# RWKV time and channel mixing followed by grouped top-4 expert routing

A Trainium2 kernel in Tile, and a series of changes to it. Each change is traced through the code, then its result is given.

Sixteen blocks of 512 tokens go through RWKV time mixing and channel mixing, mostly in `period`, which interleaves pieces of neighbouring blocks. For each token the four best of `NE` experts are chosen, and its normalised row in `x3` is scattered by indirect DMA into `xs[g]`, laid out by expert, for three groups of 10, 5 and 1 blocks. `experts` takes tiles of 256 such rows through transpose, two matmuls and a store to `ys[g]`, and `combine` adds the four gated rows of each token to the block's own result. These generators sit in `background` and are stepped by `advance()`, so that their work falls between pieces of the blocks. Tile orders the engines from the tracked accesses, and the slots of the tagged pools bound what is in flight.

## The inputs

The reference program's inputs, by name, type and shape:

~~~text
L0_attn_x: float32 [8, 1024, 256]
L0_attn_ln1_g: float32 [256]
L0_attn_ln1_b: float32 [256]
L0_attn_ln2_g: float32 [256]
L0_attn_ln2_b: float32 [256]
L0_attn_Wr: float32 [256, 256]
L0_attn_Ww: float32 [256, 256]
L0_attn_Wk: float32 [256, 256]
L0_attn_Wv: float32 [256, 256]
L0_attn_Wo: float32 [256, 256]
L0_attn_time_decay: float32 [256]
L0_attn_time_first: float32 [256]
L0_attn_Wkey: float32 [1024, 256]
L0_attn_Wval: float32 [256, 1024]
L0_attn_Wrec: float32 [256, 256]
L0_ffn_expert_sel: float32 [32, 256]
L0_ffn_keys: float32 [32, 256, 128]
L0_ffn_values: float32 [32, 128, 256]
~~~

## The kernel

This version passes the check below.

~~~python
from contextlib import ExitStack
import concourse.bass as bass
import concourse.tile as tile
from concourse import mybir
from concourse._compat import with_exitstack
from concourse.masks import make_identity
F32 = mybir.dt.float32
BF16 = mybir.dt.bfloat16
U32 = mybir.dt.uint32
I32 = mybir.dt.int32
AF = mybir.ActivationFunctionType
ALU = mybir.AluOpType
AX = mybir.AxisListType
PSUM = bass.MemoryType.PSUM
DRAM = bass.MemoryType.DRAM
ET = mybir.EngineType
P = 128
EPS = 1e-5
WKV_EPS = 1e-8
TOP = 4
PAD = 4
TAGS = 8
NOWHERE = float(1 << 20)
RUN = 8
TS = 256
GROUPS = (10, 5, 1)
@with_exitstack
def rwkv_then_routed_experts(
    ctx: ExitStack,
    tc: tile.TileContext,
    x: bass.AP,
    cols: bass.AP,
    w_att: bass.AP,
    w_key: bass.AP,
    w_val: bass.AP,
    w_sel: bass.AP,
    w_exp: bass.AP,
    out: bass.AP,
):
    nc = tc.nc
    B, S, D = x.shape
    F = w_key.shape[-1]
    NE = w_exp.shape[1]
    KC = D // P
    FC = F // P
    TB = 512
    NT = TB // P
    NB = S // TB
    SJ = TS // P
    DX = D + TAGS
    EW = KC * P + D
    const = ctx.enter_context(tc.tile_pool(name="const", bufs=1))
    keep = ctx.enter_context(tc.tile_pool(name="keep", bufs=1))
    p1 = ctx.enter_context(tc.tile_pool(name="p1", bufs=1))
    p2 = ctx.enter_context(tc.tile_pool(name="p2", bufs=2))
    p3 = ctx.enter_context(tc.tile_pool(name="p3", bufs=3))
    p4 = ctx.enter_context(tc.tile_pool(name="p4", bufs=4))
    p6 = ctx.enter_context(tc.tile_pool(name="p6", bufs=6))
    ps_a = ctx.enter_context(tc.tile_pool(name="ps_a", bufs=4, space=PSUM))
    ps_c = ctx.enter_context(tc.tile_pool(name="ps_c", bufs=4, space=PSUM))
    dram = ctx.enter_context(tc.tile_pool(name="dram", bufs=1, space=DRAM))
    blocks = [(b, n) for b in range(B) for n in range(NB)]
    groups, first = [], 0
    for size in GROUPS:
        groups.append(list(range(first, first + size)))
        first += size
    assert first == len(blocks)
    group_of = {i: g for g, members in enumerate(groups) for i in members}
    def load(i):
        b, n = blocks[i]
        xt = p3.tile([P, NT, D], F32, tag="x", name=f"x_{i}")
        nc.sync.dma_start(out=xt, in_=x[b, n * TB : (n + 1) * TB, :].rearrange("(t p) d -> p t d", p=P))
        return xt
    mine = {}
    def fetch_block(i):
        mine[i] = {"x": load(i)}
    fetch_block(0)
    ident = const.tile([P, P], F32, name="ident")
    make_identity(nc, ident)
    nhalf = const.tile([P, NT], F32, name="nhalf")
    nc.gpsimd.memset(nhalf, -0.5)
    csb = const.tile([P, 5, KC], F32, name="csb")
    nc.scalar.dma_start(out=csb, in_=cols)
    att = const.tile([P, 6, KC, D], F32, name="att")
    for m in (1, 2, 3, 0, 4, 5):
        nc.scalar.dma_start(out=att[:, m], in_=w_att[m].rearrange("(c p) e -> p c e", p=P))
    fetch_block(1)
    wkey = const.tile([P, KC, F], F32, name="wkey")
    nc.sync.dma_start(out=wkey, in_=w_key.rearrange("(c p) f -> p c f", p=P))
    wval = const.tile([P, FC, D], F32, name="wval")
    nc.sync.dma_start(out=wval, in_=w_val.rearrange("(c p) d -> p c d", p=P))
    wsel = const.tile([P, KC, NE], F32, name="wsel")
    nc.scalar.dma_start(out=wsel, in_=w_sel.rearrange("(c p) e -> p c e", p=P))
    wexp = const.tile([P, NE, EW], F32, name="wexp")
    def load_experts(part):
        es = slice(part * NE // 4, (part + 1) * NE // 4)
        tc.keep_in_program_order(nc.sync.dma_start(out=wexp[:, es], in_=w_exp[:, es]))
    W_R, W_W, W_K, W_V, W_O, W_REC = range(6)
    edec = const.tile([P, KC], F32, name="edec")
    nc.scalar.activation(edec, csb[:, 4, :], AF.Exp)
    ones = const.tile([P, P], BF16, name="ones")
    nc.gpsimd.memset(ones, 1.0)
    before = const.tile([P, P], BF16, name="before")
    nc.gpsimd.affine_select(
        before, ones, pattern=[[1, P]], compare_op=ALU.is_gt, fill=0.0, base=0, channel_multiplier=-1
    )
    region1, xs, ys, n_tiles, regions = [], [], [], [], []
    for g, members in enumerate(groups):
        gt = len(members) * TB
        r = const.tile([P, NE], F32, name=f"region1_{g}")
        nc.gpsimd.iota(
            r,
            pattern=[[gt + TS, NE]],
            base=TS + 1,
            channel_multiplier=0,
            allow_small_or_imprecise_dtypes=True,
        )
        region1.append(r)
        n_tiles.append(gt * TOP // TS + NE // 2)
        regions.append(NE * (gt + TS))
        xs.append(dram.tile([regions[g] + TS, DX], F32, name=f"xs_{g}"))
        ys.append(dram.tile([gt * TOP, D], F32, name=f"ys_{g}"))
    tile_no = const.tile([P, 1], F32, name="tile_no")
    nc.gpsimd.iota(
        tile_no, pattern=[[0, 1]], base=0, channel_multiplier=1, allow_small_or_imprecise_dtypes=True
    )
    place = const.tile([P, NT], F32, name="place")
    nc.gpsimd.iota(
        place,
        pattern=[[TOP * P, NT]],
        base=0,
        channel_multiplier=TOP,
        allow_small_or_imprecise_dtypes=True,
    )
    acc_d = [dram.tile([TB, D], F32, name=f"acc_{i}") for i in range(len(blocks))]
    def apart(kind, g, ins):
        key = f"{kind}_{g}"
        tc.declare_no_dep(ins.ins, group=key, reason="the rows are disjoint")
        tc.add_to_no_dep_group(key, ins.ins)
    def clear(g):
        zeros = p2.tile([P, DX], F32, tag="g", name=f"zeros_{g}")
        nc.gpsimd.memset(zeros, 0.0)
        nc.gpsimd.memset(zeros[:, D : D + 1], NOWHERE)
        front_rows = xs[g][: regions[g], :].rearrange("(e r) d -> e r d", e=NE)[:, :TS, :]
        fills = []
        for j in range(SJ):
            fills.append(
                nc.sync.dma_start(
                    out=front_rows[:, j * P : (j + 1) * P, :].rearrange("e p d -> p e d"),
                    in_=zeros[:, None, :].to_broadcast([P, NE, DX]),
                )
            )
            fills.append(
                nc.sync.dma_start(
                    out=xs[g][regions[g] + j * P : regions[g] + (j + 1) * P, :], in_=zeros
                )
            )
        for fill in fills:
            apart("scatter", g, fill)
    def moments(src, i, k):
        mv = p2.tile([P, NT, 2], F32, tag="mv", name=f"mv_{i}_{k}")
        for t in range(NT):
            st = p3.tile([P, 6], F32, tag="st", name=f"st_{i}_{k}_{t}")
            nc.vector.bn_stats(st, src[:, t, :])
            nc.vector.bn_aggr(mv[:, t, :], st)
        return mv
    def rsqrt(var, i, k):
        ve = p2.tile([P, NT], F32, tag="ve", name=f"ve_{i}_{k}")
        if i < 2 and k in "abc":
            nc.gpsimd.tensor_scalar(ve, var, EPS, None, ALU.add)
            rs = p2.tile([P, NT], F32, tag=f"rs_{k}", name=f"rs_{i}_{k}")
            nc.gpsimd.tensor_tensor(rs, ve, nhalf, ALU.pow)
            return rs
        nc.vector.tensor_scalar(ve, var, EPS, None, ALU.add)
        bits = p2.tile([P, NT], I32, tag="bits", name=f"bits_{i}_{k}")
        nc.vector.tensor_scalar(bits, ve.bitcast(I32), 1, None, ALU.logical_shift_right)
        rs = p2.tile([P, NT], F32, tag=f"rs_{k}", name=f"rs_{i}_{k}")
        nc.vector.tensor_scalar(rs.bitcast(I32), bits, -1.0, float(0x5F3759DF), ALU.mult, ALU.add)
        step = p2.tile([P, NT], F32, tag="step", name=f"step_{i}_{k}")
        for _ in range(3):
            nc.vector.tensor_tensor(step, ve, rs, ALU.mult)
            nc.vector.scalar_tensor_tensor(step, step, -0.5, rs, ALU.mult, ALU.mult)
            nc.vector.scalar_tensor_tensor(rs, step, 1.5, rs, ALU.add, ALU.mult)
        return rs
    def norm(src, dst, i, k):
        mv = moments(src, i, k)
        rs = rsqrt(mv[:, :, 1], i, k)
        for t in range(NT):
            nc.vector.tensor_scalar(
                dst[:, t, :], src[:, t, :], mv[:, t, 0:1], rs[:, t : t + 1], ALU.subtract, ALU.mult
            )
        return mv, rs
    def transposed(src, c, i, k):
        ps = ps_a.tile([P, TB], F32, tag="a", name=f"tr_{i}_{k}_{c}")
        for t in range(NT):
            nc.tensor.transpose(ps[:, t * P : (t + 1) * P], src[:, t, c * P : (c + 1) * P], ident)
        return ps
    def project(w, rhs, i, k):
        ps = ps_a.tile([P, TB], F32, tag="a", name=f"pj_{i}_{k}")
        for c in range(KC):
            nc.tensor.matmul(ps, w(c), rhs[:, c, :], start=(c == 0), stop=(c == KC - 1))
        return ps
    counted = {}
    routed = {}
    stores = {g: [] for g in range(len(groups))}
    def norm_a(i):
        m = mine[i]
        xa = p2.tile([P, NT, D], F32, tag="xa", name=f"xa_{i}")
        mv, rs = norm(m["x"], xa, i, "a")
        vb = p2.tile([P, NT], F32, tag="vb", name=f"vb_{i}")
        nc.vector.tensor_tensor(vb, rs, rs, ALU.mult)
        nc.vector.tensor_tensor(vb, vb, mv[:, :, 1], ALU.mult)
        m["xa"] = xa
        m["rb"] = rsqrt(vb, i, "b")
    def norm_b(i):
        m = mine[i]
        xn = p2.tile([P, NT, D], F32, tag="xn", name=f"xn1_{i}")
        for t in range(NT):
            tc.keep_in_program_order(
                nc.scalar.activation(xn[:, t, :], m["xa"][:, t, :], AF.Copy, scale=m["rb"][:, t : t + 1])
            )
        m["xn1"] = xn
    def turn_b(i):
        m = mine[i]
        xT = p3.tile([P, KC, TB], F32, tag="xT", name=f"xT1_{i}")
        for c in range(KC):
            ps = transposed(m["xn1"], c, i, "b")
            nc.scalar.activation(
                xT[:, c, :], ps, AF.Identity, bias=csb[:, 1, c : c + 1], scale=csb[:, 0, c : c + 1]
            )
        m["xT1"] = xT
    def mix_wk(i, c):
        m = mine[i]
        if c == 0:
            m["rw"] = p1.tile([P, KC, TB], F32, tag="rw", name=f"rw_{i}")
            m["tail"] = p2.tile([P, 2, KC], F32, tag="tail", name=f"tail_{i}")
        es = slice(c * P, (c + 1) * P)
        ps = project(lambda k: att[:, W_W, k, es], m["xT1"], i, f"w{c}")
        ek = p2.tile([P, TB], F32, tag="ek", name=f"ek_{i}_{c}")
        nc.scalar.activation(ek, ps, AF.Exp)
        ps = project(lambda k: att[:, W_K, k, es], m["xT1"], i, f"k{c}")
        nc.vector.tensor_tensor(ek, ps, ek, ALU.subtract)
        nc.scalar.activation(ek, ek, AF.Exp)
        m["ek", c] = ek
    def mix_vr(i, c):
        m = mine[i]
        es = slice(c * P, (c + 1) * P)
        ps = project(lambda k: att[:, W_V, k, es], m["xT1"], i, f"v{c}")
        ev = p2.tile([P, TB], F32, tag="ev", name=f"ev_{i}_{c}")
        nc.vector.tensor_tensor(ev, ps, m["ek", c], ALU.mult)
        ps = project(lambda k: att[:, W_R, k, es], m["xT1"], i, f"r{c}")
        nc.scalar.activation(m["rw"][:, c, :], ps, AF.Exp, scale=-1.0)
        m["ev", c] = ev
    def mix_scan(i, c):
        n = blocks[i][1]
        m = mine[i]
        ek, ev, rc, tail = m["ek", c], m["ev", c], m["rw"][:, c, :], m["tail"]
        last = mine[i - 1]["tail"] if n else None
        num0 = last[:, 0, c : c + 1] if n else 0.0
        den0 = last[:, 1, c : c + 1] if n else 0.0
        decay = edec[:, c : c + 1].to_broadcast([P, TB])
        nc.vector.tensor_tensor_scan(ek, decay, ek, den0, ALU.mult, ALU.add)
        nc.vector.tensor_tensor_scan(ev, decay, ev, num0, ALU.mult, ALU.add)
        if n + 1 < NB:
            nc.gpsimd.tensor_copy(tail[:, 0, c : c + 1], ev[:, TB - 1 : TB])
            nc.gpsimd.tensor_copy(tail[:, 1, c : c + 1], ek[:, TB - 1 : TB])
        nc.vector.tensor_scalar(rc, rc, 1.0, None, ALU.add)
        nc.vector.scalar_tensor_tensor(rc, ek, WKV_EPS, rc, ALU.add, ALU.mult)
        nc.vector.reciprocal(rc, rc)
        nc.vector.tensor_tensor(rc, ev, rc, ALU.mult)
    def mix_out(i):
        m = mine[i]
        rw = m["rw"]
        for h in range(NT // 2):
            ps = ps_a.tile([P, 2, D], F32, tag="a", name=f"tm_{i}_{h}")
            for j in range(2):
                t = 2 * h + j
                for c in range(KC):
                    nc.tensor.matmul(
                        ps[:, j, :],
                        rw[:, c, t * P : (t + 1) * P],
                        att[:, W_O, c, :],
                        start=(c == 0),
                        stop=(c == KC - 1),
                    )
            half = m["xa"][:, 2 * h : 2 * h + 2, :]
            nc.vector.tensor_tensor(half, ps, half, ALU.add)
    def scale_shift(src, i, k):
        mv = moments(src, i, k)
        rs = rsqrt(mv[:, :, 1], i, k)
        nb = p2.tile([P, NT], F32, tag=f"nb_{k}", name=f"nb_{i}_{k}")
        nc.vector.scalar_tensor_tensor(nb, mv[:, :, 0], -1.0, rs, ALU.mult, ALU.mult)
        return rs, nb
    def apply(src, dst, rs, nb):
        for t in range(NT):
            tc.keep_in_program_order(
                nc.scalar.activation(
                    dst[:, t, :D], src[:, t, :], AF.Identity, bias=nb[:, t : t + 1], scale=rs[:, t : t + 1]
                )
            )
    def norm_c(i):
        m = mine[i]
        m["c"] = scale_shift(m["xa"], i, "c")
        nc.gpsimd.tensor_tensor(m["x"], m["x"], m["xa"], ALU.add)
    def apply_c(i):
        m = mine[i]
        m["xn2"] = p2.tile([P, NT, D], F32, tag="xn", name=f"xn2_{i}")
        apply(m["xa"], m["xn2"], *m["c"])
    def turn_c(i):
        m = mine[i]
        xT = p3.tile([P, KC, TB], F32, tag="xT", name=f"xT2_{i}")
        for c in range(KC):
            ps = transposed(m["xn2"], c, i, "c")
            nc.scalar.activation(
                xT[:, c, :], ps, AF.Identity, bias=csb[:, 3, c : c + 1], scale=csb[:, 2, c : c + 1]
            )
        m["xT2"] = xT
    def receptance(i):
        m = mine[i]
        xT = m["xT2"]
        m["sg"] = []
        for h in range(NT // 2):
            ps = ps_a.tile([P, 2, D], F32, tag="a", name=f"rec_{i}_{h}")
            for j in range(2):
                t = 2 * h + j
                for c in range(KC):
                    nc.tensor.matmul(
                        ps[:, j, :],
                        xT[:, c, t * P : (t + 1) * P],
                        att[:, W_REC, c, :],
                        start=(c == 0),
                        stop=(c == KC - 1),
                    )
            sg = p2.tile([P, 2, D], F32, tag="sg", name=f"sg_{i}_{h}")
            nc.scalar.activation(sg, ps, AF.Tanh, scale=0.5)
            m["sg"].append(sg)
        m["cm"] = [ps_c.tile([P, 2, D], F32, tag="c", name=f"cm_{i}_{h}") for h in range(NT // 2)]
    def keys_of(i, f):
        m = mine[i]
        ps = project(lambda k: wkey[:, k, f * P : (f + 1) * P], m["xT2"], i, f"f{f}")
        k2 = p3.tile([P, TB], F32, tag="k2", name=f"k2_{i}_{f}")
        nc.scalar.activation(k2, ps, AF.Relu)
        nc.scalar.activation(k2, k2, AF.Square)
        m["k2", f] = k2
    def values_of(i, f):
        m = mine[i]
        k2 = m.pop(("k2", f))
        for t in range(NT):
            nc.tensor.matmul(
                m["cm"][t // 2][:, t % 2, :],
                k2[:, t * P : (t + 1) * P],
                wval[:, f, :],
                start=(f == 0 and t % 2 == 0),
                stop=(f == FC - 1),
                skip_group_check=True,
            )
    def channel(i, f):
        keys_of(i, f)
        if f:
            values_of(i, f - 1)
    def channel_end(i):
        m = mine[i]
        values_of(i, FC - 1)
        for h in range(NT // 2):
            half = m["x"][:, 2 * h : 2 * h + 2, :]
            sg = m["sg"][h]
            nc.vector.scalar_tensor_tensor(sg, sg, 1.0, m["cm"][h], ALU.add, ALU.mult)
            nc.vector.scalar_tensor_tensor(half, sg, 0.5, half, ALU.mult, ALU.add)
        nc.sync.dma_start(out=acc_d[i].rearrange("(t p) d -> p t d", p=P), in_=m["x"])
    def norm_d(i):
        m = mine[i]
        m["d"] = scale_shift(m["x"], i, "d")
    def apply_d(i):
        m = mine[i]
        m["x3"] = p2.tile([P, NT, DX], F32, tag="x3", name=f"x3_{i}")
        apply(m["x"], m["x3"], *m["d"])
    def turn_d(i):
        m = mine[i]
        xT = p3.tile([P, KC, TB], F32, tag="xT", name=f"xT3_{i}")
        for c in range(KC):
            nc.scalar.copy(xT[:, c, :], transposed(m["x3"], c, i, "d"))
        m["xT3"] = xT
    def gates_of(i):
        m = mine[i]
        xT = m["xT3"]
        ps = ps_a.tile([P, NT, NE], F32, tag="a", name=f"lg_{i}")
        for t in range(NT):
            for c in range(KC):
                nc.tensor.matmul(
                    ps[:, t, :],
                    xT[:, c, t * P : (t + 1) * P],
                    wsel[:, c, :],
                    start=(c == 0),
                    stop=(c == KC - 1),
                )
        el = p1.tile([P, NT, NE], F32, tag="el", name=f"el_{i}")
        nc.scalar.activation(el, ps, AF.Exp, scale=-1.0)
        nc.vector.tensor_scalar(el, el, 1.0, None, ALU.add)
        ga = p2.tile([P, NT, NE + PAD], F32, tag="ga", name=f"ga_{i}")
        nc.vector.memset(ga[:, :, NE:], -1.0)
        nc.vector.reciprocal(ga[:, :, :NE], el)
        m8 = p2.tile([P, NT, 8], F32, tag="m8", name=f"m8_{i}")
        rp = p1.tile([P, NT, NE + PAD], F32, tag="rp", name=f"rp_{i}")
        for t in range(NT):
            nc.vector.max(m8[:, t, :], ga[:, t, :])
        nc.vector.memset(m8[:, :, TOP:], -1.0)
        for t in range(NT):
            nc.vector.match_replace(rp[:, t, :], m8[:, t, :], ga[:, t, :], -2.0)
        chosen = p2.tile([P, NT, NE], BF16, tag="chosen", name=f"chosen_{i}")
        nc.vector.tensor_tensor(chosen, ga[:, :, :NE], rp[:, :, :NE], ALU.not_equal)
        m["ga"], m["chosen"] = ga, chosen
    def rows_of(i):
        m = mine[i]
        g = group_of[i]
        chosen = m["chosen"]
        ps = ps_a.tile([P, NT, NE], F32, tag="a", name=f"rank_{i}")
        prior = counted.get(g)
        nc.tensor.matmul(ps, before, chosen, start=True, stop=False, skip_group_check=True)
        for s in range(1, NT):
            nc.tensor.matmul(
                ps[:, s:, :],
                ones,
                chosen[:, : NT - s, :],
                start=False,
                stop=(s == NT - 1 and prior is None),
                skip_group_check=True,
            )
        total = p2.tile([P, NT, NE], BF16, tag="total", name=f"total_{i}")
        if prior is not None:
            nc.tensor.matmul(ps, ones, prior, start=False, stop=True, skip_group_check=True)
        key = p2.tile([P, NT, NE], F32, tag="key", name=f"key_{i}")
        nc.vector.tensor_tensor(key, ps, region1[g][:, None, :].to_broadcast([P, NT, NE]), ALU.add)
        nc.vector.tensor_tensor(key, key, chosen, ALU.mult)
        k8 = p2.tile([P, NT, 8], F32, tag="k8", name=f"k8_{i}")
        for t in range(NT):
            nc.vector.max(k8[:, t, :], key[:, t, :])
        tc.keep_in_program_order(
            nc.vector.tensor_scalar(
                m["x3"][:, :, D], place, float(groups[g].index(i) * TB * TOP), None, ALU.add
            )
        )
        nc.vector.tensor_copy(m["x3"][:, :, D + 1 :], k8[:, :, : TAGS - 1])
        row = p2.tile([P, NT, TOP], U32, tag="row", name=f"row_{i}")
        nc.vector.tensor_scalar(row, k8[:, :, :TOP], -1.0, None, ALU.add)
        chosen_sum = p2.tile([P, NE], F32, tag="csum", name=f"csum_{i}")
        nc.vector.tensor_reduce(chosen_sum, chosen.rearrange("p t e -> p e t"), AX.X, ALU.add)
        if prior is not None:
            nc.vector.tensor_tensor(chosen_sum, chosen_sum, prior[:, 0, :], ALU.add)
        nc.vector.tensor_copy(total, chosen_sum[:, None, :].to_broadcast([P, NT, NE]))
        counted[g] = total
        m["row"], m["key"], m["k8"] = row, key, k8
    waiting = []
    own_names = set()
    def scatter(i):
        waiting.extend((i, t, k) for t in range(NT) for k in range(TOP))
    def behind_others(s):
        own_names.add(s.ins.name)
        for other in reversed(nc.cur_bb.bb.instructions):
            if other.engine == ET.Pool and other.name not in own_names:
                tc.add_manual_dep(
                    s.ins,
                    other.name,
                    mybir.DependencyInfo(mybir.DependencyClass.NoSync, mybir.DependencyReason.DATA),
                    reason="the norms go first",
                )
                return
    def post(count):
        for i, t, k in waiting[:count]:
            m = mine[i]
            g = group_of[i]
            s = nc.gpsimd.indirect_dma_start(
                out=xs[g],
                out_offset=bass.IndirectOffsetOnAxis(ap=m["row"][:, t, k : k + 1], axis=0),
                in_=m["x3"][:, t, :],
                in_offset=None,
            )
            apart("scatter", g, s)
            behind_others(s)
        del waiting[:count]
    def gates_by_row(i):
        m = mine[i]
        eq = p1.tile([P, NT, NE], F32, tag="eq", name=f"eq_{i}")
        gate = keep.tile([P, NT, TOP], F32, name=f"gate_{i}")
        for k in range(TOP):
            nc.vector.tensor_tensor(
                eq, m["key"], m["k8"][:, :, k : k + 1].to_broadcast([P, NT, NE]), ALU.is_equal
            )
            nc.vector.tensor_tensor(eq, eq, m["ga"][:, :, :NE], ALU.mult)
            nc.vector.tensor_reduce(gate[:, :, k], eq, AX.X, ALU.add)
        routed[i] = gate
    tables = {}
    def tile_table(g):
        T = n_tiles[g]
        H = TS // 2
        assert T <= P
        scratch = p2.tile([P, NT * D], F32, tag="xn", name=f"scratch_{g}")
        taken = [0]
        def small(shape, name, dtype=F32):
            size = 1
            for n in shape:
                size *= n
            words = size // 2 if dtype == BF16 else size
            part = scratch[:, taken[0] : taken[0] + words]
            taken[0] += words
            part = part if dtype == F32 else part.bitcast(dtype)
            return part.rearrange("p (a b) -> p a b", a=shape[0]) if len(shape) == 2 else part
        ps = ps_a.tile([P, NE], F32, tag="a", name=f"count_{g}")
        nc.tensor.matmul(ps, ones, counted[g][:, 0, :], start=True, stop=True)
        up = small([NE], "up", I32)
        nc.vector.tensor_scalar(up, ps, float(H - 1), None, ALU.add)
        base = small([NE], "base")
        nc.vector.tensor_tensor(base, ps, region1[g], ALU.add)
        fh_i = small([2, NE], "fhi", I32)
        nc.vector.tensor_scalar(fh_i[:, 0, :], up, 8, None, ALU.logical_shift_right)
        nc.vector.tensor_scalar(fh_i[:, 1, :], up, 7, 1, ALU.logical_shift_right, ALU.bitwise_and)
        fh = small([2, NE], "fh")
        nc.vector.tensor_copy(fh, fh_i)
        one = small([NE], "one")
        nc.vector.memset(one, 1.0)
        end = small([2, NE], "end")
        for k in range(2):
            nc.vector.tensor_tensor_scan(end[:, k, :], one, fh[:, k, :], 0.0, ALU.mult, ALU.add)
        row = small([2, NE], "row")
        nc.vector.tensor_tensor(row[:, 0, :], end[:, 0, :], fh[:, 0, :], ALU.subtract)
        nc.vector.scalar_tensor_tensor(row[:, 0, :], row[:, 0, :], float(TS), base, ALU.mult, ALU.add)
        nc.vector.scalar_tensor_tensor(
            row[:, 1, :], fh[:, 0, :], float(-TS), base, ALU.mult, ALU.add
        )
        nc.vector.tensor_scalar(row[:, 0, :], row[:, 0, :], float(-TS - 1), None, ALU.add)
        nc.vector.tensor_scalar(row[:, 1, :], row[:, 1, :], float(H - TS - 1), None, ALU.add)
        rise = small([2, NE - 1], "rise")
        nc.vector.tensor_tensor(rise, row[:, :, 1:], row[:, :, : NE - 1], ALU.subtract)
        number = small([3], "number")
        nc.vector.tensor_copy(number[:, 0:1], tile_no)
        for k in range(2):
            nc.vector.tensor_scalar(
                number[:, 1 + k : 2 + k], tile_no, -2.0, float(2 * (T - 1) + k), ALU.mult, ALU.add
            )
        past = small([3, NE], "past")
        for k in range(3):
            nc.vector.tensor_scalar(
                past[:, k, :], end[:, min(k, 1), :], number[:, k : k + 1], None, ALU.is_le
            )
        what = small([2, 3], "what")
        nc.vector.tensor_reduce(what[:, 0, :], past, AX.X, ALU.add)
        nc.vector.tensor_scalar(what[:, 0, :], what[:, 0, :], float(NE - 1), None, ALU.min)
        climb = small([3, NE - 1], "climb")
        for k in range(3):
            nc.vector.tensor_tensor(
                climb[:, k, :], past[:, k, : NE - 1], rise[:, min(k, 1), :], ALU.mult
            )
        nc.vector.tensor_reduce(what[:, 1, :], climb, AX.X, ALU.add)
        for k in range(3):
            nc.vector.tensor_tensor(
                what[:, 1, k : k + 1], what[:, 1, k : k + 1], row[:, min(k, 1), 0:1], ALU.add
            )
        down = small([2], "down")
        nc.vector.tensor_scalar(down[:, 0:1], tile_no, float(TS), None, ALU.mult)
        nc.vector.tensor_scalar(down[:, 1:2], down[:, 0:1], float(H), None, ALU.add)
        nc.vector.tensor_tensor(what[:, 1, 0:1], what[:, 1, 0:1], down[:, 0:1], ALU.subtract)
        live = small([3], "live")
        nc.vector.tensor_scalar(live, past[:, :, NE - 1], -1.0, 1.0, ALU.mult, ALU.add)
        say = small([2, 2], "say")
        nc.vector.tensor_copy(say[:, 0, :], what[:, 0, 1:])
        half = small([2], "half")
        nc.vector.tensor_scalar(half, what[:, 1, 1:], float(-regions[g]), None, ALU.add)
        nc.vector.tensor_tensor(half, half, live[:, 1:], ALU.mult)
        nc.vector.tensor_scalar(say[:, 1, :], half, float(regions[g]), None, ALU.add)
        whole = small([2, 2], "whole")
        nc.vector.tensor_copy(whole, what[:, :, 0:1].to_broadcast([P, 2, 2]))
        nc.vector.tensor_scalar(whole[:, 1, 1:], whole[:, 1, 1:], float(H), None, ALU.add)
        nc.vector.tensor_tensor(whole, whole, say, ALU.subtract)
        nc.vector.scalar_tensor_tensor(
            say, whole, live[:, 0:1], say, ALU.mult, ALU.add
        )
        yield
        stride = len(groups[g]) * TB + TS
        diag = small([2, P], "diag", BF16)
        ps = ps_a.tile([P, 2, P], F32, tag="a", name=f"all_{g}")
        for k in range(2):
            nc.vector.tensor_scalar(diag[:, k, :], ident, say[:, 0, k : k + 1], None, ALU.mult)
        nc.tensor.matmul(ps, ones, diag, start=True, stop=True)
        limit = p1.tile([P, 2, P], F32, tag="limit", name=f"limit_{g}")
        nc.vector.tensor_scalar(limit, ps, float(stride), float(stride + TS // 2), ALU.mult, ALU.add)
        ps = ps_a.tile([4, P], F32, tag="a", name=f"tr_say_{g}")
        nc.tensor.transpose(ps, say.rearrange("p a b -> p (a b)"), ident)
        table = keep.tile([4, P], I32, name=f"table_{g}")
        nc.vector.tensor_copy(table, ps)
        tables[g] = table, limit
    WHY = "made from counts that sum to the group's choices"
    def experts(g, pause):
        table, limit = tables[g]
        T = n_tiles[g]
        EXPERT, ROW = range(0, 4, 2)
        most = {EXPERT: NE - 1, ROW: regions[g]}
        whole_only = T - NE // 2
        ahead = {}
        def value(t, column, half, engine):
            start = t - t % RUN if t < whole_only else t - (t - whole_only) % RUN
            if (engine, start, column, half) not in ahead:
                stop = min(start + RUN, whole_only if t < whole_only else T)
                _, ahead[engine, start, column, half] = nc.values_load_multi_w_load_instructions(
                    table[column + half : column + half + 1, start:stop],
                    engines=[engine],
                    min_val=0,
                    max_val=most[column],
                    skip_runtime_bounds_check_because=WHY,
                )
            return ahead[engine, start, column, half][t - start]
        def parts(t):
            return [(0, 0, SJ)] if t < whole_only else [(j, j, j + 1) for j in range(SJ)]
        latest = {}
        def pinned(ins):
            before_it = latest.get(ins.ins.engine)
            if before_it is not None:
                tc.add_manual_dep(
                    ins.ins,
                    before_it,
                    mybir.DependencyInfo(mybir.DependencyClass.NoSync, mybir.DependencyReason.DATA),
                    reason="the tiles keep their order",
                )
            latest[ins.ins.engine] = ins.ins.name
            return ins
        def fetch(t):
            xg = p3.tile([P, SJ, DX], F32, tag="xg", name=f"xg_{g}_{t}")
            for half, j0, j1 in parts(t):
                at = value(t, ROW, half, ET.SP)
                n = j1 - j0
                source = xs[g][bass.ds(at, n * P), :].rearrange("(p j) d -> p j d", j=n)
                nc.sync.dma_start(out=xg[:, j0:j1, :], in_=source)
            return xg
        def places(t, xg):
            later = p2.tile([P, SJ, TOP], F32, tag="later", name=f"later_{g}_{t}")
            pinned(
                nc.vector.tensor_tensor(
                    later,
                    xg[:, :, D + 1 : D + 1 + TOP],
                    limit[:, :, t : t + 1].to_broadcast([P, SJ, TOP]),
                    ALU.is_gt,
                )
            )
            order = p2.tile([P, SJ], F32, tag="order", name=f"order_{g}_{t}")
            pinned(nc.vector.tensor_reduce(order, later, AX.X, ALU.add))
            to = p6.tile([P, SJ], U32, tag="to", name=f"to_{g}_{t}")
            pinned(nc.vector.tensor_tensor(to, order, xg[:, :, D], ALU.add))
            return to
        def keys(t):
            ks = []
            for half, _, _ in parts(t):
                e = value(t, EXPERT, half, ET.DVE)
                key = p4.tile([P, KC * P], F32, tag="key", name=f"key_{g}_{t}_{half}")
                pinned(nc.vector.tensor_copy(key, wexp[:, bass.ds(e, 1), : KC * P]))
                ks.append(key)
            return ks
        def turn(t, xg):
            ps = ps_a.tile([P, KC, TS], F32, tag="a", name=f"trx_{g}_{t}")
            for c in range(KC):
                for j in range(SJ):
                    last = pinned(
                        nc.tensor.transpose(
                            ps[:, c, j * P : (j + 1) * P], xg[:, j, c * P : (c + 1) * P], ident
                        )
                    )
            return ps, last
        def hidden(t, xgT, ks):
            ps = ps_a.tile([P, TS], F32, tag="a", name=f"ph_{g}_{t}")
            for key, (_, j0, j1) in zip(ks, parts(t)):
                cols = slice(j0 * P, j1 * P)
                for c in range(KC):
                    last = pinned(
                        nc.tensor.matmul(
                            ps[:, cols],
                            key[:, c * P : (c + 1) * P],
                            xgT[:, c, cols],
                            start=(c == 0),
                            stop=(c == KC - 1),
                        )
                    )
            return ps, last
        def result(t, hs):
            ps = ps_c.tile([P, SJ, D], F32, tag="c", name=f"po_{g}_{t}")
            for half, j0, j1 in parts(t):
                e = value(t, EXPERT, half, ET.PE)
                for j in range(j0, j1):
                    last = pinned(
                        nc.tensor.matmul(
                            ps[:, j, :],
                            hs[:, j * P : (j + 1) * P],
                            wexp[:, bass.ds(e, 1), KC * P :],
                            start=True,
                            stop=True,
                        )
                    )
            return ps, last
        def send(yg, to):
            for j in range(SJ):
                s = nc.gpsimd.indirect_dma_start(
                    out=ys[g],
                    out_offset=bass.IndirectOffsetOnAxis(ap=to[:, j : j + 1], axis=0),
                    in_=yg[:, j, :],
                    in_offset=None,
                    bounds_check=len(groups[g]) * TB * TOP - 1,
                    oob_is_err=False,
                )
                apart("store", g, s)
        def after(ins, pe):
            if pinned(ins) and pe is not None:
                tc.add_manual_dep(
                    ins.ins,
                    pe.ins.name,
                    mybir.DependencyInfo(mybir.DependencyClass.Sync, mybir.DependencyReason.DATA),
                    reason="one signal for three stages",
                )
        fetched, turned, made, ks, to = {}, {}, {}, {}, {}
        FETCH, STAGE = 2, 2
        for step in range(-FETCH, T + 2 * STAGE):
            if step + FETCH < T:
                fetched[step + FETCH] = fetch(step + FETCH)
            if step < 0:
                continue
            if step == 0:
                for _ in range(pause):
                    yield
            r, h = step - 2 * STAGE, step - STAGE
            signal = None
            if 0 <= r < T:
                po, signal = result(r, made.pop(r))
            if 0 <= h < T:
                ph, signal = hidden(h, turned.pop(h), ks.pop(h))
            if step < T:
                xg = fetched.pop(step)
                trx, signal = turn(step, xg)
            if step < T:
                xgT = turned[step] = p3.tile([P, KC, TS], F32, tag="xgT", name=f"xgT_{g}_{step}")
                move = nc.scalar.copy if g else nc.vector.tensor_copy
                after(move(xgT, trx), signal)
                to[step] = places(step, xg)
            if step < T:
                ks[step] = keys(step)
            if 0 <= h < T:
                hs = made[h] = p3.tile([P, TS], F32, tag="hs", name=f"hs_{g}_{h}")
                after(nc.scalar.activation(hs, ph, AF.Relu), signal)
            if 0 <= r < T:
                yg = p3.tile([P, SJ, D], F32, tag="yg", name=f"yg_{g}_{r}")
                after(nc.scalar.copy(yg, po), signal)
                send(yg, to.pop(r))
            yield
    def combine(g):
        parts = [(i, t) for i in groups[g] for t in range(NT)]
        got, sums = {}, {}
        def begin(j):
            i, t = parts[j]
            if t == 0:
                sums[i] = p3.tile([P, NT, D], F32, tag="x", name=f"ac_{i}")
                nc.sync.dma_start(out=sums[i], in_=acc_d[i].rearrange("(t p) d -> p t d", p=P))
        def gather(j):
            i, t = parts[j]
            tags = ("g", "xn", "xa") if g == len(groups) - 1 else ("g",)
            g4 = p2.tile([P, TOP, D], F32, tag=tags[j % len(tags)], name=f"g_{i}_{t}")
            first = TOP * (groups[g].index(i) * TB + t * P)
            rows = ys[g][first : first + TOP * P, :].rearrange("(p k) d -> p k d", k=TOP)
            nc.sync.dma_start(out=g4, in_=rows)
            got[j] = [g4[:, k, :] for k in range(TOP)]
        def add(j):
            i, t = parts[j]
            ac = sums[i][:, t, :]
            for k, gk in enumerate(got.pop(j)):
                nc.vector.scalar_tensor_tensor(
                    ac, gk, routed[i][:, t, k : k + 1], ac, ALU.mult, ALU.add
                )
        def end(j):
            i, t = parts[j]
            b, n = blocks[i]
            last = i == total_blocks - 1
            if last:
                rows = out[b, n * TB + t * P : n * TB + (t + 1) * P, :]
                nc.sync.dma_start(out=rows, in_=sums[i][:, t, :])
            elif t == NT - 1:
                rows = out[b, n * TB : (n + 1) * TB, :].rearrange("(t p) d -> p t d", p=P)
                nc.sync.dma_start(out=rows, in_=sums[i])
        wait = 5 if g == len(groups) - 1 else 2
        for step in range(len(parts) + wait + 1):
            for piece, late in ((begin, 0), (gather, 1), (add, wait), (end, wait + 1)):
                if 0 <= step - late < len(parts):
                    piece(step - late)
            yield
    total_blocks = len(blocks)
    background = []
    def advance():
        post(1)
        for entry in list(background):
            entry[2] += entry[1]
            while entry[2] >= 1.0:
                entry[2] -= 1.0
                try:
                    next(entry[0])
                except StopIteration:
                    background.remove(entry)
                    break
    def drain():
        while background:
            advance()
    def beside(stream, rate):
        next(stream)
        background.append([stream, rate, 0.0])
    def do(piece, i, *args):
        if 0 <= i < total_blocks:
            piece(i, *args)
    def period(i):
        do(norm_d, i - 1)
        if i:
            do(mix_wk, i + 1, 0)
        advance()
        do(turn_c, i)
        if i:
            do(mix_vr, i + 1, 0)
        advance()
        do(apply_d, i - 1)
        do(fetch_block, i + 2)
        do(receptance, i)
        advance()
        do(channel, i, 0)
        if i:
            do(mix_scan, i + 1, 0)
        advance()
        if i:
            do(mix_wk, i + 1, 1)
        do(turn_d, i - 1)
        do(norm_a, i + 2)
        advance()
        do(channel, i, 1)
        advance()
        if i:
            do(mix_vr, i + 1, 1)
        advance()
        do(channel, i, 2)
        do(mix_scan, i + 1, 1)
        advance()
        do(gates_of, i - 1)
        do(channel, i, 3)
        do(norm_b, i + 2)
        advance()
        do(channel, i, 4)
        advance()
        do(mix_out, i + 1)
        do(norm_c, i + 1)
        advance()
        do(channel, i, 5)
        do(rows_of, i - 1)
        do(scatter, i - 1)
        do(turn_b, i + 2)
        advance()
        do(channel, i, 6)
        advance()
        do(channel, i, 7)
        do(gates_by_row, i - 1)
        advance()
        do(apply_c, i + 1)
        do(channel_end, i)
        advance()
    STEPS = 16
    norm_a(0)
    norm_b(0)
    turn_b(0)
    mix_wk(0, 0)
    mix_vr(0, 0)
    norm_a(1)
    mix_wk(0, 1)
    mix_scan(0, 0)
    mix_vr(0, 1)
    norm_b(1)
    mix_scan(0, 1)
    turn_b(1)
    clear(0)
    mix_wk(1, 0)
    mix_vr(1, 0)
    mix_out(0)
    norm_c(0)
    mix_wk(1, 1)
    mix_vr(1, 1)
    apply_c(0)
    mix_scan(1, 0)
    def run(g, wait, pause):
        making = tile_table(g)
        next(making)
        for _ in range(wait):
            yield
        for _ in making:
            pass
        yield from experts(g, pause)
    for i in range(total_blocks + 1):
        if i == groups[0][-1] + 2:
            post(len(waiting))
            beside(run(0, 6, 4), (n_tiles[0] + 9) / (STEPS * 3))
        if i == groups[0][-1] + 5:
            drain()
            beside(combine(0), 0.5)
        if i == groups[1][-1] + 2:
            post(len(waiting))
            beside(run(1, 4, 0), 1.6)
        period(i)
        if i < 2:
            clear(i + 1)
        elif i < 6:
            load_experts(i - 2)
    post(len(waiting))
    making = tile_table(2)
    next(making)
    for _ in range(2):
        advance()
    for _ in making:
        pass
    drain()
    beside(combine(1), 0.7)
    beside(experts(2, 0), 1)
    drain()
    beside(combine(2), 1)
    drain()
def kernel(
    L0_attn_x, L0_attn_ln1_g, L0_attn_ln1_b, L0_attn_ln2_g, L0_attn_ln2_b, L0_attn_Wr, L0_attn_Ww,
    L0_attn_Wk, L0_attn_Wv, L0_attn_Wo, L0_attn_time_decay, L0_attn_time_first, L0_attn_Wkey,
    L0_attn_Wval, L0_attn_Wrec, L0_ffn_expert_sel, L0_ffn_keys, L0_ffn_values,
):
    import numpy as np
    import concourse.bacc as bacc
    from concourse.bass_utils import run_bass_kernel_spmd
    a = np.asarray
    x = a(L0_attn_x)
    D = x.shape[-1]
    vectors = (L0_attn_ln1_g, L0_attn_ln1_b, L0_attn_ln2_g, L0_attn_ln2_b, L0_attn_time_decay)
    weights = (L0_attn_Wr, L0_attn_Ww, L0_attn_Wk, L0_attn_Wv, L0_attn_Wo, L0_attn_Wrec)
    keys = a(L0_ffn_keys)
    NE, _, ES = keys.shape
    given = {
        "x": x,
        "cols": np.stack([a(v) for v in vectors]).reshape(len(vectors), D // P, P).transpose(2, 0, 1),
        "w_att": np.stack([a(w).T for w in weights]),
        "w_key": a(L0_attn_Wkey).T,
        "w_val": a(L0_attn_Wval).T,
        "w_sel": a(L0_ffn_expert_sel).T,
        "w_exp": np.concatenate(
            [
                keys.reshape(NE, D // P, P, ES).transpose(2, 0, 1, 3).reshape(P, NE, -1),
                a(L0_ffn_values).transpose(1, 0, 2),
            ],
            axis=-1,
        ),
    }
    nc = bacc.Bacc("TRN2", target_bir_lowering=False, num_devices=1)
    arrays, args = {}, []
    for name, v in given.items():
        v = np.ascontiguousarray(v)
        arrays[f"in_{name}"] = v
        args.append(nc.dram_tensor(f"in_{name}", v.shape, mybir.dt.from_np(v.dtype), kind="ExternalInput").ap())
    args.append(nc.dram_tensor("out_0", x.shape, F32, kind="ExternalOutput").ap())
    with tile.TileContext(nc) as tc:
        rwkv_then_routed_experts(tc, *args)
    r = run_bass_kernel_spmd(nc, [arrays], core_ids=[0])
    return r.results[0]["out_0"]
~~~

## The check

Each version is built for the chip and then run in the instruction-level simulator with its race detector on. The run must end, and the outputs must be finite and agree with the reference within bounds. A version can fail by a data race (a PSUM bank conflict among them), a semaphore race, a deadlock, NaN or inf, wrong values, a read of memory that it has not written, or a refusal by the build. The simulator fills memory that was never written with NaN and refuses most reads of bytes that still belong to an earlier tile. Tile gives a tile its slot at its first write; tiles of one tag take their slots in the order in which the code first writes them, while other ready work may be reordered; a deadlock over slots is found when the kernel is built.

## Change 1, to the kernel above

~~~diff
--- before.py
+++ after.py
@@ -23,7 +23,7 @@
 NOWHERE = float(1 << 20)
 RUN = 8
 TS = 256
-GROUPS = (10, 5, 1)
+GROUPS = ((10, 6, 2.2, 4, 0.5), (5, 4, 1.6, 4, 0.7), (1, 2, 1.0, 2, 1.0))
 @with_exitstack
 def rwkv_then_routed_experts(
     ctx: ExitStack,
@@ -61,7 +61,7 @@
     dram = ctx.enter_context(tc.tile_pool(name="dram", bufs=1, space=DRAM))
     blocks = [(b, n) for b in range(B) for n in range(NB)]
     groups, first = [], 0
-    for size in GROUPS:
+    for size, *_ in GROUPS:
         groups.append(list(range(first, first + size)))
         first += size
     assert first == len(blocks)
@@ -789,20 +789,19 @@
     def advance():
         post(1)
         for entry in list(background):
-            entry[2] += entry[1]
-            while entry[2] >= 1.0:
-                entry[2] -= 1.0
+            entry[1] += 1.0
+            while entry[1] > 0.0:
                 try:
-                    next(entry[0])
+                    entry[1] -= 1.0 / next(entry[0])
                 except StopIteration:
                     background.remove(entry)
                     break
     def drain():
         while background:
             advance()
-    def beside(stream, rate):
+    def beside(stream):
         next(stream)
-        background.append([stream, rate, 0.0])
+        background.append([stream, 0.0])
     def do(piece, i, *args):
         if 0 <= i < total_blocks:
             piece(i, *args)
@@ -880,41 +879,38 @@
     mix_vr(1, 1)
     apply_c(0)
     mix_scan(1, 0)
-    def run(g, wait, pause):
+    done = set()
+    def expert_group(g, wait, tiles, pause, sums):
         making = tile_table(g)
         next(making)
         for _ in range(wait):
-            yield
+            yield 1.0
         for _ in making:
             pass
-        yield from experts(g, pause)
+        while g and ("tiles", g - 1) not in done:
+            yield 1.0
+        for _ in experts(g, 0 if g else 4):
+            yield tiles
+        done.add(("tiles", g))
+        for _ in range(pause):
+            yield 1.0
+        while g and ("sums", g - 1) not in done:
+            yield 1.0
+        for _ in combine(g):
+            yield sums
+        done.add(("sums", g))
     for i in range(total_blocks + 1):
-        if i == groups[0][-1] + 2:
-            post(len(waiting))
-            beside(run(0, 6, 4), (n_tiles[0] + 9) / (STEPS * 3))
-        if i == groups[0][-1] + 5:
-            drain()
-            beside(combine(0), 0.5)
-        if i == groups[1][-1] + 2:
-            post(len(waiting))
-            beside(run(1, 4, 0), 1.6)
+        for g, (size, *pace) in enumerate(GROUPS):
+            if i == groups[g][-1] + 2:
+                post(len(waiting))
+                beside(expert_group(g, *pace))
         period(i)
         if i < 2:
             clear(i + 1)
         elif i < 6:
             load_experts(i - 2)
     post(len(waiting))
-    making = tile_table(2)
-    next(making)
-    for _ in range(2):
-        advance()
-    for _ in making:
-        pass
-    drain()
-    beside(combine(1), 0.7)
-    beside(experts(2, 0), 1)
-    drain()
-    beside(combine(2), 1)
+    beside(expert_group(len(groups) - 1, *GROUPS[-1][1:]))
     drain()
 def kernel(
     L0_attn_x, L0_attn_ln1_g, L0_attn_ln1_b, L0_attn_ln2_g, L0_attn_ln2_b, L0_attn_Wr, L0_attn_Ww,
~~~

Each group's table, tiles and sums become one background stream, `expert_group`, which paces itself by yielded rates and waits on `done` for the group before. Two things are to be checked: whether the `ac_` tiles of `combine(0)` find `x` slots without holding up the running blocks, and whether `done` keeps all reads of one group's `limit` ahead of the next group's first tile.

`beside` runs the first of six waits and five more cost one `advance` each. `experts` yields T + 8 times, T = 80 + `NE // 2`, at 1/2.2 each, and `pause` costs 4: more than 49 in all. A `period` holds 15 `advance()` calls, so `combine(0)` writes its first `ac_` tile after period 13. The last block tile of tag `x` comes from `fetch_block(15)` in period 13, so no block queues behind a sum. At most two `ac_` tiles are open: a block's `end` follows its `begin` by six steps, and the block after the next begins after eight.

`limit` has one buffer, and group 2's table can be emitted while group 1 has tiles left. Its `limit` write waits for group 1's last `places` and meanwhile keeps one of four `ps_a` slots; a step takes two. `done.add(("tiles", g))` follows the whole loop over `experts`, so every `xg` and `later` tile of group 1 precedes group 2's first. No read of the old `limit` waits for the new one.

Verdict: it passes the check.

Result: the version passed the check.

## Change 2, on top of change 1

~~~diff
--- before.py
+++ after.py
@@ -55,7 +55,7 @@
     p2 = ctx.enter_context(tc.tile_pool(name="p2", bufs=2))
     p3 = ctx.enter_context(tc.tile_pool(name="p3", bufs=3))
     p4 = ctx.enter_context(tc.tile_pool(name="p4", bufs=4))
-    p6 = ctx.enter_context(tc.tile_pool(name="p6", bufs=6))
+    p16 = ctx.enter_context(tc.tile_pool(name="p16", bufs=16))
     ps_a = ctx.enter_context(tc.tile_pool(name="ps_a", bufs=4, space=PSUM))
     ps_c = ctx.enter_context(tc.tile_pool(name="ps_c", bufs=4, space=PSUM))
     dram = ctx.enter_context(tc.tile_pool(name="dram", bufs=1, space=DRAM))
@@ -489,6 +489,7 @@
             nc.vector.tensor_reduce(gate[:, :, k], eq, AX.X, ALU.add)
         routed[i] = gate
     tables = {}
+    blocks_over = []
     def tile_table(g):
         T = n_tiles[g]
         H = TS // 2
@@ -622,7 +623,8 @@
             latest[ins.ins.engine] = ins.ins.name
             return ins
         def fetch(t):
-            xg = p3.tile([P, SJ, DX], F32, tag="xg", name=f"xg_{g}_{t}")
+            tag = "xT" if blocks_over and t % 2 else "xg"
+            xg = p3.tile([P, SJ, DX], F32, tag=tag, name=f"xg_{g}_{t}")
             for half, j0, j1 in parts(t):
                 at = value(t, ROW, half, ET.SP)
                 n = j1 - j0
@@ -641,7 +643,7 @@
             )
             order = p2.tile([P, SJ], F32, tag="order", name=f"order_{g}_{t}")
             pinned(nc.vector.tensor_reduce(order, later, AX.X, ALU.add))
-            to = p6.tile([P, SJ], U32, tag="to", name=f"to_{g}_{t}")
+            to = p16.tile([P, SJ], U32, tag="to", name=f"to_{g}_{t}")
             pinned(nc.vector.tensor_tensor(to, order, xg[:, :, D], ALU.add))
             return to
         def keys(t):
@@ -747,7 +749,7 @@
             yield
     def combine(g):
         parts = [(i, t) for i in groups[g] for t in range(NT)]
-        got, sums = {}, {}
+        got, sums = [], {}
         def begin(j):
             i, t = parts[j]
             if t == 0:
@@ -755,34 +757,47 @@
                 nc.sync.dma_start(out=sums[i], in_=acc_d[i].rearrange("(t p) d -> p t d", p=P))
         def gather(j):
             i, t = parts[j]
-            tags = ("g", "xn", "xa") if g == len(groups) - 1 else ("g",)
+            tags = ("g", "xn", "xa") if blocks_over else ("g",)
             g4 = p2.tile([P, TOP, D], F32, tag=tags[j % len(tags)], name=f"g_{i}_{t}")
             first = TOP * (groups[g].index(i) * TB + t * P)
             rows = ys[g][first : first + TOP * P, :].rearrange("(p k) d -> p k d", k=TOP)
             nc.sync.dma_start(out=g4, in_=rows)
-            got[j] = [g4[:, k, :] for k in range(TOP)]
-        def add(j):
+            got.append((j, [g4[:, k, :] for k in range(TOP)]))
+        def add():
+            j, rows = got.pop(0)
             i, t = parts[j]
             ac = sums[i][:, t, :]
-            for k, gk in enumerate(got.pop(j)):
+            for k, gk in enumerate(rows):
                 nc.vector.scalar_tensor_tensor(
                     ac, gk, routed[i][:, t, k : k + 1], ac, ALU.mult, ALU.add
                 )
+            return j
         def end(j):
             i, t = parts[j]
             b, n = blocks[i]
-            last = i == total_blocks - 1
-            if last:
+            if i == total_blocks - 1:
                 rows = out[b, n * TB + t * P : n * TB + (t + 1) * P, :]
                 nc.sync.dma_start(out=rows, in_=sums[i][:, t, :])
             elif t == NT - 1:
                 rows = out[b, n * TB : (n + 1) * TB, :].rearrange("(t p) d -> p t d", p=P)
                 nc.sync.dma_start(out=rows, in_=sums[i])
-        wait = 5 if g == len(groups) - 1 else 2
-        for step in range(len(parts) + wait + 1):
-            for piece, late in ((begin, 0), (gather, 1), (add, wait), (end, wait + 1)):
-                if 0 <= step - late < len(parts):
-                    piece(step - late)
+        begin(0)
+        yield
+        added = []
+        for j in range(len(parts)):
+            if j + 1 < len(parts):
+                begin(j + 1)
+            gather(j)
+            while len(got) > (5 if blocks_over else 1):
+                added.append(add())
+            while len(added) > 1:
+                end(added.pop(0))
+            yield
+        while got or added:
+            if got:
+                added.append(add())
+            if len(added) > 1 or not got:
+                end(added.pop(0))
             yield
     total_blocks = len(blocks)
     background = []
@@ -909,6 +924,7 @@
             clear(i + 1)
         elif i < 6:
             load_experts(i - 2)
+    blocks_over.append(True)
     post(len(waiting))
     beside(expert_group(len(groups) - 1, *GROUPS[-1][1:]))
     drain()
~~~

The sums of `combine` now run on queues, the `to` tiles get sixteen buffers, and `blocks_over` lets tiles and gathers borrow tags the blocks used. Two things are to be checked: whether `add` and `end` handle every part once, with at most three `ac_` tiles open, and whether gathers in `xn` and `xa` find slots beside `scratch_2` when `blocks_over` changes mid-stream.

`gather` appends part `j` to `got`, `add` moves the oldest to `added`, and `end` takes the oldest there; the closing loop runs until both are empty, so each part passes once, in order. With the flag set, iteration `j` adds part j-5 and ends j-6. Block q opens at iteration 4q-1 and ends at 4q+9; block q+3 opens at 4q+11. Three tiles are open in three `x` slots, and the last block tile there is read by `apply_d(15)` before the flag.

The flag is set after period 16; `turn_c(15)` and `apply_c(15)`, the last block readers in `xn` and `xa`, stand in periods 15 and 14. `scratch_2` takes one `xn` slot, and its table is finished in the second `advance`. `combine(0)` gathers once in two and uses `xn` every third time, so its second `xn` gather comes after the last read of `scratch_2`. Six pending gathers make two per tag. A part left in `g` at the switch can hold back a gather, but its `add` needs no later tile.

Verdict: it passes the check.

Result: the version passed the check.

## Change 3, on top of change 2

~~~diff
--- before.py
+++ after.py
@@ -714,12 +714,12 @@
                     reason="one signal for three stages",
                 )
         fetched, turned, made, ks, to = {}, {}, {}, {}, {}
-        FETCH, STAGE = 2, 2
-        for step in range(-FETCH, T + 2 * STAGE):
-            if step + FETCH < T:
-                fetched[step + FETCH] = fetch(step + FETCH)
-            if step < 0:
-                continue
+        STAGE = 2
+        coming = 0
+        for step in range(T + 2 * STAGE):
+            while coming < min(T, step + (5 if blocks_over else 3)):
+                fetched[coming] = fetch(coming)
+                coming += 1
             if step == 0:
                 for _ in range(pause):
                     yield
@@ -743,7 +743,8 @@
                 hs = made[h] = p3.tile([P, TS], F32, tag="hs", name=f"hs_{g}_{h}")
                 after(nc.scalar.activation(hs, ph, AF.Relu), signal)
             if 0 <= r < T:
-                yg = p3.tile([P, SJ, D], F32, tag="yg", name=f"yg_{g}_{r}")
+                tag = "k2" if blocks_over and r % 2 else "yg"
+                yg = p3.tile([P, SJ, D], F32, tag=tag, name=f"yg_{g}_{r}")
                 after(nc.scalar.copy(yg, po), signal)
                 send(yg, to.pop(r))
             yield
~~~

Once `blocks_over` is set, `experts` fetches four tiles ahead instead of two, and odd `yg` tiles go to the tag `k2`. Two things are to be checked: whether the tiles fetched ahead fit the three `xg` and three `xT` slots, also where the lookahead grows mid-group, and whether every `k2` tile of the blocks is released before a `yg` tile needs its slot.

Without the flag, step s holds tiles s to s+2, all in `xg`; with it, s to s+4, at most three even ones in `xg` and three odd ones in `xT`. The last block tile in `xT` is read by `gates_of(15)` in period 16, before the flag. Group 1 starts step 0 in that period's fourth `advance`, and twelve advances at 1.6 run steps 0 to 19, leaving tiles 20 and 21 in `xg`. Step 20 fetches 22 and 24 into `xg` and 23 into `xT`: four tiles for three `xg` slots. Tile 24 waits for tile 20, whose `turn` and `places` stand in the same step and need nothing fetched after it. Step 22 holds 22, 24 and 26, which fit.

The last `k2` tile of a block is written by `channel(15, 7)` and read by `values_of(i, FC - 1)` in `channel_end(15)`, both in period 15. Period 16 makes none, and `blocks_over` is set after it. All three `k2` slots are therefore free for odd `yg` tiles, each released by its own `send`.

Verdict: it passes the check.

Result: the version passed the check.

## Change 4, on top of change 1

~~~diff
--- before.py
+++ after.py
@@ -879,26 +879,21 @@
     mix_vr(1, 1)
     apply_c(0)
     mix_scan(1, 0)
-    done = set()
-    def expert_group(g, wait, tiles, pause, sums):
+    def run(g, wait, pause):
         making = tile_table(g)
         next(making)
         for _ in range(wait):
-            yield 1.0
+            yield
         for _ in making:
             pass
-        while g and ("tiles", g - 1) not in done:
-            yield 1.0
-        for _ in experts(g, 0 if g else 4):
+        yield from experts(g, pause)
+    def expert_group(g, wait, tiles, pause, sums):
+        for _ in run(g, wait, 4 if g == 0 else 0):
             yield tiles
-        done.add(("tiles", g))
         for _ in range(pause):
-            yield 1.0
-        while g and ("sums", g - 1) not in done:
             yield 1.0
         for _ in combine(g):
             yield sums
-        done.add(("sums", g))
     for i in range(total_blocks + 1):
         for g, (size, *pace) in enumerate(GROUPS):
             if i == groups[g][-1] + 2:
~~~

The `done` waits go, so each `expert_group` runs its table, tiles and sums at its own pace, whatever the group before is doing. Two things are to be checked: whether tiles of two groups can share the `xg` slots while `limit` has one buffer, and whether two `combine` streams open at once can share the `x` and `g` slots.

Group 1's `run` starts at period 16. Fifteen advances at 1.6 give 24 yields: three remaining waits and steps 0 to 20. Two advances of `drain` bring it to step 24 of T = 40 + `NE // 2`, with two tiles fetched ahead. In the second of them group 2 finishes its table and emits three fetches and its first `places`.

Group 2's `limit` needs the single `p1` slot, held until group 1's last `places`. Group 2's first `later` tile reads the new `limit`, and it precedes group 1's next `later` tile in the code. Tiles of one tag are first written in that order, so group 1's `places` waits for group 2's, which waits for group 1's: the circle is closed. The three `xg` slots keep two tiles of group 1 and the first of group 2, all waiting for their `places`, so group 2's next fetch finds none.

`combine(0)` and `combine(1)` each open two `ac_` tiles at a time, so these two streams ask for four of three `x` slots. `end` frees one only after rows of `ys[g]` are added, and the stopped tiles store no more rows for groups 1 and 2. Their sums keep their slots too, as a consequence of the first circle, and a gather of group 0 that follows one of theirs in tag `g` waits behind it.

Verdict: it deadlocks.

Result: the version deadlocked.

~~~text
DeadlockException: Deadlock detected!
Tile limit_2_12528 (needed by I-12529, InstTensorScalarPtr from kernel.py::584) is waiting for a slot of tag 'limit' of pool 'p1' (bufs=1); all of that tag's slots are held by limit_1_11329.
Tile xg_2_1_12553 (needed by I-12554, InstDMACopy from kernel.py::630) is waiting for a slot of tag 'xg' of pool 'p3' (bufs=3); all of that tag's slots are held by xg_1_25_12441, xg_1_26_12474, xg_2_0_12534.
Tile ac_11_15216 (needed by I-15217, InstDMACopy from kernel.py::755) is waiting for a slot of tag 'x' of pool 'p3' (bufs=3); all of that tag's slots are held by ac_10_15164, ac_15_15198, ac_8_15145.
If the tiles on a line above must be live at the same time, raise bufs= for their tag or give some of them another tag.
  line 947, in kernel: with tile.TileContext(nc) as tc:
~~~

## Change 5, on top of change 2

~~~diff
--- before.py
+++ after.py
@@ -714,12 +714,12 @@
                     reason="one signal for three stages",
                 )
         fetched, turned, made, ks, to = {}, {}, {}, {}, {}
-        FETCH, STAGE = 2, 2
-        for step in range(-FETCH, T + 2 * STAGE):
-            if step + FETCH < T:
-                fetched[step + FETCH] = fetch(step + FETCH)
-            if step < 0:
-                continue
+        STAGE = 2
+        coming = 0
+        for step in range(T + 2 * STAGE):
+            while coming < min(T, step + (5 if blocks_over else 3)):
+                fetched[coming] = fetch(coming)
+                coming += 1
             if step == 0:
                 for _ in range(pause):
                     yield
@@ -743,7 +743,8 @@
                 hs = made[h] = p3.tile([P, TS], F32, tag="hs", name=f"hs_{g}_{h}")
                 after(nc.scalar.activation(hs, ph, AF.Relu), signal)
             if 0 <= r < T:
-                yg = p3.tile([P, SJ, D], F32, tag="yg", name=f"yg_{g}_{r}")
+                tag = "k2" if blocks_over and r % 2 else "yg"
+                yg = p3.tile([P, SJ, D], F32, tag=tag, name=f"yg_{g}_{r}")
                 after(nc.scalar.copy(yg, po), signal)
                 send(yg, to.pop(r))
             yield
@@ -802,7 +803,8 @@
     total_blocks = len(blocks)
     background = []
     def advance():
-        post(1)
+        last_of_group = waiting and waiting[0][0] in [members[-1] for members in groups]
+        post(4 if last_of_group else 1)
         for entry in list(background):
             entry[1] += 1.0
             while entry[1] > 0.0:
@@ -820,6 +822,12 @@
     def do(piece, i, *args):
         if 0 <= i < total_blocks:
             piece(i, *args)
+    def route(i):
+        do(rows_of, i)
+        do(scatter, i)
+        for g, (_, *pace) in enumerate(GROUPS):
+            if i == groups[g][-1]:
+                beside(expert_group(g, *pace))
     def period(i):
         do(norm_d, i - 1)
         if i:
@@ -856,12 +864,14 @@
         advance()
         do(channel, i, 4)
         advance()
+        if i + 1 >= total_blocks:
+            route(i - 1)
         do(mix_out, i + 1)
         do(norm_c, i + 1)
         advance()
         do(channel, i, 5)
-        do(rows_of, i - 1)
-        do(scatter, i - 1)
+        if i + 1 < total_blocks:
+            route(i - 1)
         do(turn_b, i + 2)
         advance()
         do(channel, i, 6)
@@ -902,6 +912,8 @@
             yield 1.0
         for _ in making:
             pass
+        while any(group_of[i] == g for i, _, _ in waiting):
+            yield 1.0
         while g and ("tiles", g - 1) not in done:
             yield 1.0
         for _ in experts(g, 0 if g else 4):
@@ -915,18 +927,13 @@
             yield sums
         done.add(("sums", g))
     for i in range(total_blocks + 1):
-        for g, (size, *pace) in enumerate(GROUPS):
-            if i == groups[g][-1] + 2:
-                post(len(waiting))
-                beside(expert_group(g, *pace))
+        if i == total_blocks:
+            blocks_over.append(True)
         period(i)
         if i < 2:
             clear(i + 1)
         elif i < 6:
             load_experts(i - 2)
-    blocks_over.append(True)
-    post(len(waiting))
-    beside(expert_group(len(groups) - 1, *GROUPS[-1][1:]))
     drain()
 def kernel(
     L0_attn_x, L0_attn_ln1_g, L0_attn_ln1_b, L0_attn_ln2_g, L0_attn_ln2_b, L0_attn_Wr, L0_attn_Ww,
~~~

The lookahead in `experts` grows, `yg` borrows `k2`, `route` starts each `expert_group` after its last block's `scatter`, and `advance` posts that block's scatters four at a time. Two things are to be checked: whether `xg` tiles in `xT` leave a slot for `xT3_15` in the last period, and whether an `x3` tile's scatters can issue without waiting on work behind that slot's next tile.

`blocks_over` is set before period 16. Block 14's scatters leave four per `advance` in that period's first four, so `experts` of group 1 begins in the fourth and runs steps 0 and 1. They fetch tiles 0 to 5, with 1, 3 and 5 in the three `xT` slots. `turn_d(15)` comes next: its `xT3_15` takes the slot of tile 1, read in step 1. Until `gates_of(15)` two slots remain, and odd tile t takes that of t-4, whose `turn` and `places` in step t-4 need nothing fetched after it.

A block queues 16 scatters and a period posts 15, so by block 8 three are emitted after `apply_d(10)`, which needs that slot. `behind_others` ties them to `norm_c(11)` or the tail copies of `mix_scan(12, 0)`, whose matmuls stand before `turn_d(10)`; none needs `x3_10`. Block 9 empties the queue four at a time before the first `send`. Blocks 10 to 13 then finish posting before `apply_d(i + 2)`, block 13 in the last `advance` of period 15.

Verdict: it passes the check.

Result: the version passed the check.
